# A change to a kernel

A Trainium2 kernel in Tile. Each change is traced through the code before it is run; then its result is given, and at the end why.

## The inputs

From the reference program:

~~~python
kernel_name = 'mk_prb_d1_jaxref_r8_0d6f52'
_drawn_inputs = setup_inputs
def setup_inputs(seed: int=0):
    np.random.seed(seed)
    _w = jnp.asarray
    def _L0_attn_setup():
        import jax, jax.numpy as jnp
        import numpy as np
        DIM_IN, DIM_K, DIM_V, N_QUERY = (128, 128, 128, 8)
        def _kaiming_uniform(key, shape):
            fan_in = shape[-2] if len(shape) > 1 else shape[-1]
            gain = 1.0 / np.sqrt(3.0)
            bound = gain * np.sqrt(3.0 / fan_in)
            return jax.random.uniform(key, shape, jnp.float32, -bound, bound)
        key = jax.random.key(seed)
        kx, kq, kk, kv, ko = jax.random.split(key, 5)
        x = jax.random.normal(kx, (4, 256, DIM_IN), dtype=jnp.float32)
        proj_q = _kaiming_uniform(kq, (N_QUERY, DIM_IN, DIM_K))
        proj_k = _kaiming_uniform(kk, (DIM_IN, DIM_K))
        proj_v = _kaiming_uniform(kv, (DIM_IN, DIM_V))
        proj_o = _kaiming_uniform(ko, (N_QUERY, DIM_IN, DIM_V))
        return {'x': x, 'proj_q': proj_q, 'proj_k': proj_k, 'proj_v': proj_v, 'proj_o': proj_o}
    _L0_attn_in = _L0_attn_setup()
    def _L0_ffn_setup():
        import jax, jax.numpy as jnp
        import numpy as np
        A, M, H = (4, 128, 128)
        E, N = (8, 512)
        key = jax.random.key(seed)
        kx, k1, k2 = jax.random.split(key, 3)
        x = jax.random.normal(kx, (A, M, H), dtype=jnp.float32)
        w1 = jax.random.normal(k1, (E, H, N), dtype=jnp.float32) * 0.02
        w2 = jax.random.normal(k2, (E, N, H), dtype=jnp.float32) * 0.02
        return {'x': x, 'w1': w1, 'w2': w2}
    _L0_ffn_in = _L0_ffn_setup()
    _d = {'L0_attn_x': _L0_attn_in['x'], 'L0_attn_proj_q': _L0_attn_in['proj_q'], 'L0_attn_proj_k': _L0_attn_in['proj_k'], 'L0_attn_proj_v': _L0_attn_in['proj_v'], 'L0_attn_proj_o': _L0_attn_in['proj_o'], 'L0_ffn_w1': _L0_ffn_in['w1'], 'L0_ffn_w2': _L0_ffn_in['w2']}
    _x0 = _d['L0_attn_x']
    _d['L0_attn_x'] = jax.random.normal(jax.random.fold_in(jax.random.key(seed), 1), (8, 1024, 128), dtype=_x0.dtype)
    del _x0
    return _d
def setup_inputs(seed=0):
    import zlib
    import numpy as np
    out = dict(_drawn_inputs(seed))
    spreads = {}
    factors = {}
    for name, (base, spread) in spreads.items():
        noise = np.random.default_rng([zlib.crc32(name.encode()), seed]).standard_normal(out[name].shape)
        drawn = base * np.exp(spread * noise) if base else spread * noise
        out[name] = jnp.asarray(drawn.astype(out[name].dtype))
    for name, factor in factors.items():
        out[name] = (out[name] * factor).astype(out[name].dtype)
    return out
~~~

## The kernel

This version passes the check below.

~~~python
from collections import deque
from contextlib import ExitStack
import concourse.bass as bass
import concourse.tile as tile
from concourse import mybir
from concourse.bass import ts
from concourse.masks import make_identity
from concourse._compat import with_exitstack
F32 = mybir.dt.float32
AF = mybir.ActivationFunctionType
ALU = mybir.AluOpType
AX = mybir.AxisListType
PSUM = bass.MemoryType.PSUM
@with_exitstack
def kernel_body(
    ctx: ExitStack,
    tc: tile.TileContext,
    x: bass.AP,
    proj_q: bass.AP,
    proj_k: bass.AP,
    proj_v: bass.AP,
    proj_o: bass.AP,
    w1: bass.AP,
    w2: bass.AP,
    out: bass.AP,
):
    nc = tc.nc
    P = 128
    EPS = 1e-5
    B, S, D = x.shape
    H = proj_q.shape[0]
    NE, _, NF = w1.shape
    NB = S // P
    GN = 4
    GS = GN * P
    NG = NB // GN
    NFC = NF // P
    Q = 32
    NQ = P // Q
    NC = NB
    assert D == P and S % GS == 0 and NF == GS
    const = ctx.enter_context(tc.tile_pool(name="const", bufs=1))
    batch = ctx.enter_context(tc.tile_pool(name="batch", bufs=2))
    work = ctx.enter_context(tc.tile_pool(name="work", bufs=2))
    small = ctx.enter_context(tc.tile_pool(name="small", bufs=4))
    ps_sc = ctx.enter_context(tc.tile_pool(name="ps_sc", bufs=2, space=PSUM))
    ps_o = ctx.enter_context(tc.tile_pool(name="ps_o", bufs=2, space=PSUM))
    ps_m = ctx.enter_context(tc.tile_pool(name="ps_m", bufs=2, space=PSUM))
    xs, xns, xnTs, kTs, vs, accs, qTs = {}, {}, {}, {}, {}, {}, {}
    def load_x(b):
        xs[b] = batch.tile([P, NB, D], F32, tag="x", name=f"x_{b}")
        nc.sync.dma_start(xs[b], x[b].rearrange("(c p) d -> p c d", p=P))
    load_x(0)
    wk = const.tile([P, P], F32, tag="wk", name="wk")
    wv = const.tile([P, P], F32, tag="wv", name="wv")
    wq = const.tile([P, H, P], F32, tag="wq", name="wq")
    wo = const.tile([P, H, P], F32, tag="wo", name="wo")
    w1s = const.tile([P, NE, NF], F32, tag="w1s", name="w1s")
    w2s = const.tile([P, NE, NFC, D], F32, tag="w2s", name="w2s")
    nc.sync.dma_start(wk, proj_k)
    nc.sync.dma_start(wq, proj_q.rearrange("h d k -> d h k"))
    nc.sync.dma_start(wv, proj_v)
    nc.sync.dma_start(wo, proj_o.rearrange("h d v -> d h v"))
    nc.sync.dma_start(w1s, w1.rearrange("e h n -> h e n"))
    nc.sync.dma_start(w2s, w2.rearrange("e (c p) h -> p e c h", p=P))
    ident = const.tile([P, P], F32, tag="ident", name="ident")
    make_identity(nc, ident)
    eps = const.tile([P, 1], F32, tag="eps", name="eps")
    nc.gpsimd.memset(eps, EPS)
    woT = const.tile([P, H, P], F32, tag="woT", name="woT")
    w1T = const.tile([P, NE, NFC, P], F32, tag="w1T", name="w1T")
    wf = const.tile([P, P], F32, tag="wf", name="wf")
    def misc(name):
        return ps_m.tile([P, GN, P], F32, tag="misc", name=name)
    def flat(t):
        return t.rearrange("p c x -> p (c x)")
    def out_weights(g):
        def run():
            pt = misc(f"pwo_{g}")
            for c in range(GN):
                nc.tensor.transpose(pt[:, c, :], wo[:, g * GN + c, :], ident)
            nc.scalar.copy(woT[:, ts(g, GN), :], pt)
        return run
    def ffn_weights_t(e):
        def run():
            pt = misc(f"pw1_{e}")
            for c in range(NFC):
                nc.tensor.transpose(pt[:, c, :], w1s[:, e, ts(c, P)], ident)
            nc.scalar.copy(w1T[:, e], pt)
        return run
    def ffn_weights():
        pw = misc("pwf")
        for i in range(NE * NFC):
            e, c = divmod(i, NFC)
            nc.tensor.matmul(
                pw[:, 0, :],
                lhsT=w1T[:, e, c, :],
                rhs=w2s[:, e, c, :],
                start=(i == 0),
                stop=(i == NE * NFC - 1),
            )
        nc.vector.tensor_copy(wf, pw[:, 0, :])
    def ffn(b, g):
        def run():
            pf = misc(f"pf_{b}_{g}")
            for c in range(GN):
                nc.tensor.matmul(
                    pf[:, c, :],
                    lhsT=xnTs[b][:, ts(g * GN + c, P)],
                    rhs=wf,
                    start=True,
                    stop=True,
                )
            a = accs[b][:, ts(g, GN), :]
            nc.vector.tensor_add(a, pf, a)
        return run
    def layernorm(b):
        def run():
            st = small.tile([P, NB, 6], F32, tag="st", name=f"st_{b}")
            mv = small.tile([P, NB, 2], F32, tag="mv", name=f"mv_{b}")
            sd = small.tile([P, NB], F32, tag="sd", name=f"sd_{b}")
            rstd = small.tile([P, NB], F32, tag="rstd", name=f"rstd_{b}")
            for c in range(NB):
                nc.vector.bn_stats(st[:, c, :], xs[b][:, c, :])
                nc.vector.bn_aggr(mv[:, c, :], st[:, c, :])
            nc.scalar.activation(sd, mv[:, :, 1], AF.Sqrt, bias=eps)
            nc.vector.reciprocal(rstd, sd)
            xns[b] = batch.tile([P, NB, D], F32, tag="xn", name=f"xn_{b}")
            for c in range(NB):
                nc.gpsimd.tensor_scalar(
                    xns[b][:, c, :],
                    xs[b][:, c, :],
                    mv[:, c, 0:1],
                    rstd[:, c : c + 1],
                    ALU.subtract,
                    ALU.mult,
                )
            xnTs[b] = batch.tile([P, S], F32, tag="xnT", name=f"xnT_{b}")
            kTs[b] = batch.tile([P, S], F32, tag="kT", name=f"kT_{b}")
            vs[b] = batch.tile([P, NB, P], F32, tag="v", name=f"v_{b}")
            accs[b] = batch.tile([P, NB, D], F32, tag="acc", name=f"acc_{b}")
        return run
    def xn_t(b, g):
        def run():
            pt = misc(f"pxn_{b}_{g}")
            for c in range(GN):
                nc.tensor.transpose(pt[:, c, :], xns[b][:, g * GN + c, :], ident)
            nc.scalar.copy(xnTs[b][:, ts(g, GS)], flat(pt))
        return run
    def keys(b, g):
        def run():
            pk = misc(f"pk_{b}_{g}")
            nc.tensor.matmul(
                flat(pk), lhsT=wk, rhs=xnTs[b][:, ts(g, GS)], start=True, stop=True
            )
            nc.vector.tensor_copy(kTs[b][:, ts(g, GS)], flat(pk))
        return run
    def values(b, g):
        def run():
            pv = misc(f"pv_{b}_{g}")
            for c in range(GN):
                nc.tensor.matmul(
                    pv[:, c, :],
                    lhsT=xnTs[b][:, ts(g * GN + c, P)],
                    rhs=wv,
                    start=True,
                    stop=True,
                )
            nc.scalar.copy(vs[b][:, ts(g, GN), :], pv)
        return run
    def queries(b, h, g):
        def run():
            if g == 0:
                qTs[b, h] = work.tile([P, S], F32, tag="qT", name=f"qT_{b}_{h}")
            pq = misc(f"pq_{b}_{h}_{g}")
            nc.tensor.matmul(
                flat(pq), lhsT=wq[:, h, :], rhs=xnTs[b][:, ts(g, GS)], start=True, stop=True
            )
            nc.scalar.copy(qTs[b, h][:, ts(g, GS)], flat(pq))
        return run
    def prepare(b):
        return (
            [layernorm(b)]
            + [xn_t(b, g) for g in range(NG)]
            + [keys(b, g) for g in range(NG)]
            + [values(b, g) for g in range(NG)]
        )
    steps = [(b, h, n) for b in range(B) for h in range(H) for n in range(NB)]
    groups = [(b, h, g) for b in range(B) for h in range(H) for g in range(NG)]
    es, sums, turned, eTs, oTs, pos = {}, {}, {}, {}, {}, {}
    def logits(i):
        b, h, n = steps[i]
        k, j = divmod(i, GN)
        if j == 0:
            sums[k] = small.tile([P, GN], F32, tag="sums", name=f"sums_{k}")
        pl = ps_sc.tile([P, S], F32, tag="sc", name=f"pl_{i}")
        for g in range(NG):
            nc.tensor.matmul(
                pl[:, ts(g, GS)],
                lhsT=qTs[b, h][:, ts(n, P)],
                rhs=kTs[b][:, ts(g, GS)],
                start=True,
                stop=True,
            )
        nmax = small.tile([P, 1], F32, tag="nmax", name=f"nmax_{i}")
        nc.vector.reduce_max(nmax, pl, AX.X, negate=True)
        es[i] = work.tile([P, S], F32, tag="e", name=f"e_{i}", bufs=3)
        nc.scalar.activation(
            es[i], pl, AF.Exp, bias=nmax, accum_out=sums[k][:, j : j + 1]
        )
    def weights_t(i):
        k, j = divmod(i, GN)
        if j == 0:
            turned[k] = work.tile([P, NQ, NC, GN, Q], F32, tag="turned", name=f"turned_{k}")
        nc.vector.transpose(
            turned[k].rearrange("p k c t q -> p c k t q")[:, :, :, j, :],
            es.pop(i).rearrange("p (c k q) -> p c k q", k=NQ, q=Q),
        )
        if j == GN - 1:
            move_blocks(k)
    def move_blocks(k):
        src = turned.pop(k)
        eTs[k] = work.tile([P, NQ, NC, GN, Q], F32, tag="eT", name=f"eT_{k}")
        for r in range(NQ):
            for d in range(NQ):
                nc.sync.dma_start(eTs[k][ts(d, Q), r], src[ts(r, Q), d])
    def weighted_values(k, part):
        b, h, g = groups[k]
        if part == 0:
            pos[k] = ps_o.tile([P, GS], F32, tag="o", name=f"po_{k}")
        per = NB // GN
        for m in range(part * per, (part + 1) * per):
            nc.tensor.matmul(
                pos[k],
                lhsT=vs[b][:, m, :],
                rhs=eTs[k][:, :, m],
                start=(m == 0),
                stop=(m == NB - 1),
            )
        if part == GN - 1:
            oTs[k] = work.tile([P, GS], F32, tag="oT", name=f"oT_{k}")
            nc.scalar.copy(
                oTs[k].rearrange("v (t r q) -> v r t q", t=GN, q=Q),
                pos.pop(k).rearrange("v (r t q) -> v r t q", r=NQ, q=Q),
            )
            del eTs[k]
    def project_out(k):
        b, h, g = groups[k]
        oT = oTs.pop(k)
        py = misc(f"py_{k}")
        for c in range(GN):
            nc.tensor.matmul(
                py[:, c, :], lhsT=oT[:, ts(c, P)], rhs=woT[:, h, :], start=True, stop=True
            )
        rinv = small.tile([P, GN], F32, tag="rinv", name=f"rinv_{k}")
        nc.vector.reciprocal(rinv, sums.pop(k))
        for c in range(GN):
            a = accs[b][:, g * GN + c, :]
            nc.vector.scalar_tensor_tensor(
                a,
                py[:, c, :],
                rinv[:, c : c + 1],
                xs[b][:, g * GN + c, :] if h == 0 else a,
                ALU.mult,
                ALU.add,
            )
        if h == H - 1:
            nc.sync.dma_start(
                out[b].rearrange("(c p) d -> p c d", p=P)[:, ts(g, GN), :],
                accs[b][:, ts(g, GN), :],
            )
    for task in prepare(0) + [queries(0, 0, g) for g in range(NG)]:
        task()
    tasks = deque([out_weights(g) for g in range(H // GN)])
    tasks.extend(ffn_weights_t(e) for e in range(NE))
    tasks.append(ffn_weights)
    LAG = 2 * GN
    for i in range(len(steps) + LAG + 2):
        if i < len(steps):
            b, h, n = steps[i]
            if n == 0 and h == H // 4 and b + 1 < B:
                load_x(b + 1)
            if n == 0 and h == H // 2 and b + 1 < B:
                tasks.extend(prepare(b + 1))
            if n == 0 and h == 3:
                tasks.extend(ffn(b, g) for g in range(NG))
            if n == 0 and i + NB < len(steps):
                b2, h2, _ = steps[i + NB]
                tasks.extendleft(queries(b2, h2, g) for g in reversed(range(NG)))
            logits(i)
        k, r = divmod(i - (LAG + GN), GN)
        if r == 0 and k >= 0:
            project_out(k)
        elif tasks:
            tasks.popleft()()
        if 0 <= i - 1 < len(steps):
            weights_t(i - 1)
        k, part = divmod(i - LAG, GN)
        if 0 <= k < len(groups):
            weighted_values(k, part)
    assert not tasks and not es and not eTs and not oTs
_INS = [
    "L0_attn_x",
    "L0_attn_proj_q",
    "L0_attn_proj_k",
    "L0_attn_proj_v",
    "L0_attn_proj_o",
    "L0_ffn_w1",
    "L0_ffn_w2",
]
_OUTS = [((8, 1024, 128), "float32")]
def kernel(**inputs):
    import numpy as _np
    import concourse.bacc as _bacc
    import concourse.tile as _tile
    from concourse import mybir as _mybir
    from concourse.bass_utils import run_bass_kernel_spmd as _run
    nc = _bacc.Bacc("TRN2", target_bir_lowering=False, num_devices=1)
    arrays, args = {}, []
    for name in _INS:
        a = _np.ascontiguousarray(inputs[name])
        arrays[f"in_{name}_dram"] = a
        args.append(nc.dram_tensor(f"in_{name}_dram", a.shape, _mybir.dt.from_np(a.dtype), kind="ExternalInput").ap())
    for i, (shape, dtype) in enumerate(_OUTS):
        dt = _mybir.dt.from_np(_np.dtype(dtype))
        args.append(nc.dram_tensor(f"out_{i}_dram", shape, dt, kind="ExternalOutput").ap())
    with _tile.TileContext(nc) as tc:
        kernel_body(tc, *args)
    r = _run(nc, [arrays], core_ids=[0])
    got = tuple(r.results[0][f"out_{i}_dram"] for i in range(len(_OUTS)))
    return got[0]
~~~

## The check

Each version is built for the chip and then run in the instruction-level simulator with its race detector on. The run must end, and the outputs must be finite and agree with the reference within bounds. A version can fail by a data race, a semaphore race, a deadlock, NaN or inf, wrong values, a read of memory that it has not written, or a refusal by the build. The simulator fills memory that was never written with NaN and refuses most reads of bytes that still belong to an earlier tile. Tile gives a tile its slot at its first write; tiles of one tag take their slots in the order in which the code first writes them, while other ready work may be reordered; a deadlock over slots is found when the kernel is built.

## Change 1, to the kernel above

~~~diff
--- before.py
+++ after.py
@@ -1,4 +1,3 @@
-from collections import deque
 from contextlib import ExitStack
 import concourse.bass as bass
 import concourse.tile as tile
@@ -25,7 +24,9 @@
     out: bass.AP,
 ):
     nc = tc.nc
+    ctx.enter_context(tc.manual_schedule())
     P = 128
+    HP = P // 2
     EPS = 1e-5
     B, S, D = x.shape
     H = proj_q.shape[0]
@@ -33,185 +34,198 @@
     NB = S // P
     GN = 4
     GS = GN * P
-    NG = NB // GN
     NFC = NF // P
     Q = 32
     NQ = P // Q
-    NC = NB
-    assert D == P and S % GS == 0 and NF == GS
+    HC = NB // 2
+    assert D == P and S == 2 * GS and NB == 2 * GN and NF == GS and H == 2 * GN
+    assert NE * NFC == 32 and B >= 2
+    NS = B * H * NB
+    LAG = 12
     const = ctx.enter_context(tc.tile_pool(name="const", bufs=1))
     batch = ctx.enter_context(tc.tile_pool(name="batch", bufs=2))
     work = ctx.enter_context(tc.tile_pool(name="work", bufs=2))
+    late = ctx.enter_context(tc.tile_pool(name="late", bufs=1))
     small = ctx.enter_context(tc.tile_pool(name="small", bufs=4))
     ps_sc = ctx.enter_context(tc.tile_pool(name="ps_sc", bufs=2, space=PSUM))
-    ps_o = ctx.enter_context(tc.tile_pool(name="ps_o", bufs=2, space=PSUM))
-    ps_m = ctx.enter_context(tc.tile_pool(name="ps_m", bufs=2, space=PSUM))
-    xs, xns, xnTs, kTs, vs, accs, qTs = {}, {}, {}, {}, {}, {}, {}
-    def load_x(b):
+    ps_acc = ctx.enter_context(tc.tile_pool(name="ps_acc", bufs=1, space=PSUM))
+    def blocks(t):
+        return t.rearrange("p (c d) -> p c d", d=P)
+    def slot(name):
+        return ps_sc.tile([P, S], F32, tag="sc", name=name)
+    xs, xns, xnTs, qTs, vfs = {}, {}, {}, {}, {}
+    def load_x(b, parts):
         xs[b] = batch.tile([P, NB, D], F32, tag="x", name=f"x_{b}")
-        nc.sync.dma_start(xs[b], x[b].rearrange("(c p) d -> p c d", p=P))
-    load_x(0)
-    wk = const.tile([P, P], F32, tag="wk", name="wk")
-    wv = const.tile([P, P], F32, tag="wv", name="wv")
-    wq = const.tile([P, H, P], F32, tag="wq", name="wq")
-    wo = const.tile([P, H, P], F32, tag="wo", name="wo")
-    w1s = const.tile([P, NE, NF], F32, tag="w1s", name="w1s")
-    w2s = const.tile([P, NE, NFC, D], F32, tag="w2s", name="w2s")
-    nc.sync.dma_start(wk, proj_k)
-    nc.sync.dma_start(wq, proj_q.rearrange("h d k -> d h k"))
+        rows = x[b].rearrange("(c p) d -> p c d", p=P)
+        n = NB // parts
+        for i in range(parts):
+            nc.sync.dma_start(xs[b][:, ts(i, n), :], rows[:, ts(i, n), :])
+    def scratch(tag, size, pool=work, bufs=None):
+        return pool.tile([P, size], F32, tag=tag, name=f"scratch_{tag}", bufs=bufs)
+    TURNED = NQ * NB * Q * GN
+    VF = GN * 7 * HC * HP
+    s_q = scratch("turned", TURNED)
+    wk, wq = s_q[:, :P], blocks(s_q[:, P : P + H * P])
+    wkT = s_q[:, (H + 1) * P : (H + 2) * P]
+    wqT = blocks(s_q[:, (H + 2) * P : (2 * H + 2) * P])
+    wkqT = blocks(s_q[:, (H + 1) * P : (H + 3) * P])
+    s_v = scratch("vf", VF, batch)
+    wv, wo = s_v[:, :P], blocks(s_v[:, P : P + H * P])
+    wvT = s_v[:, (H + 1) * P : (H + 2) * P]
+    woT = blocks(s_v[:, (H + 2) * P : (2 * H + 2) * P])
+    w1T = blocks(s_v[:, (2 * H + 2) * P : (2 * H + 2 + NE * NFC) * P])
+    w1s = blocks(scratch("g1", TURNED, bufs=1))
+    w2s = blocks(scratch("g0", TURNED))
+    nc.scalar.dma_start(wk, proj_k)
+    nc.scalar.dma_start(wq[:, :1], proj_q[:1].rearrange("h d k -> d h k"))
+    load_x(0, 2)
+    nc.scalar.dma_start(wq[:, 1:], proj_q[1:].rearrange("h d k -> d h k"))
     nc.sync.dma_start(wv, proj_v)
+    nc.sync.dma_start(
+        w1s.rearrange("p (e c) x -> p e (c x)", e=NE), w1.rearrange("e h n -> h e n")
+    )
     nc.sync.dma_start(wo, proj_o.rearrange("h d v -> d h v"))
-    nc.sync.dma_start(w1s, w1.rearrange("e h n -> h e n"))
-    nc.sync.dma_start(w2s, w2.rearrange("e (c p) h -> p e c h", p=P))
+    nc.sync.dma_start(
+        w2s.rearrange("p (e c) h -> p e c h", e=NE), w2.rearrange("e (c p) h -> p e c h", p=P)
+    )
     ident = const.tile([P, P], F32, tag="ident", name="ident")
     make_identity(nc, ident)
     eps = const.tile([P, 1], F32, tag="eps", name="eps")
     nc.gpsimd.memset(eps, EPS)
-    woT = const.tile([P, H, P], F32, tag="woT", name="woT")
-    w1T = const.tile([P, NE, NFC, P], F32, tag="w1T", name="w1T")
+    warm = const.tile([P, 2], F32, tag="warm", name="warm")
+    nc.scalar.activation(warm[:, 0:1], eps, AF.Sqrt)
+    sel = const.tile([P, 3, P], F32, tag="sel", name="sel")
+    nc.gpsimd.memset(sel, 0.0)
+    lo, hi = slice(0, HP), slice(HP, P)
+    for k, rows, cols in (
+        (0, lo, lo),
+        (0, hi, lo),
+        (0, hi, hi),
+        (1, lo, hi),
+        (1, hi, hi),
+        (2, lo, hi),
+        (2, hi, lo),
+    ):
+        nc.gpsimd.tensor_copy(sel[rows, k, cols], ident[rows, rows])
+    wqk = const.tile([P, H, P], F32, tag="wqk", name="wqk")
+    wvo = const.tile([P, H, P], F32, tag="wvo", name="wvo")
     wf = const.tile([P, P], F32, tag="wf", name="wf")
-    def misc(name):
-        return ps_m.tile([P, GN, P], F32, tag="misc", name=name)
-    def flat(t):
-        return t.rearrange("p c x -> p (c x)")
-    def out_weights(g):
-        def run():
-            pt = misc(f"pwo_{g}")
-            for c in range(GN):
-                nc.tensor.transpose(pt[:, c, :], wo[:, g * GN + c, :], ident)
-            nc.scalar.copy(woT[:, ts(g, GN), :], pt)
-        return run
-    def ffn_weights_t(e):
-        def run():
-            pt = misc(f"pw1_{e}")
-            for c in range(NFC):
-                nc.tensor.transpose(pt[:, c, :], w1s[:, e, ts(c, P)], ident)
-            nc.scalar.copy(w1T[:, e], pt)
-        return run
-    def ffn_weights():
-        pw = misc("pwf")
-        for i in range(NE * NFC):
-            e, c = divmod(i, NFC)
+    moments = const.tile([P, B, NB, 2], F32, tag="moments", name="moments")
+    rstd = const.tile([P, B, NB], F32, tag="rstd", name="rstd")
+    def transposed(dst, srcs, name, engine=None):
+        pt = blocks(slot(name))
+        for c, src in enumerate(srcs):
+            nc.tensor.transpose(pt[:, c, :], src, ident)
+        nc.scalar.copy(dst, pt[:, : len(srcs), :])
+    def wqk_product(first, n):
+        pt = blocks(slot(f"pwqk_{first}"))
+        for c in range(n):
             nc.tensor.matmul(
-                pw[:, 0, :],
-                lhsT=w1T[:, e, c, :],
-                rhs=w2s[:, e, c, :],
-                start=(i == 0),
-                stop=(i == NE * NFC - 1),
-            )
-        nc.vector.tensor_copy(wf, pw[:, 0, :])
-    def ffn(b, g):
-        def run():
-            pf = misc(f"pf_{b}_{g}")
-            for c in range(GN):
-                nc.tensor.matmul(
-                    pf[:, c, :],
-                    lhsT=xnTs[b][:, ts(g * GN + c, P)],
-                    rhs=wf,
-                    start=True,
-                    stop=True,
-                )
-            a = accs[b][:, ts(g, GN), :]
-            nc.vector.tensor_add(a, pf, a)
-        return run
-    def layernorm(b):
-        def run():
-            st = small.tile([P, NB, 6], F32, tag="st", name=f"st_{b}")
-            mv = small.tile([P, NB, 2], F32, tag="mv", name=f"mv_{b}")
-            sd = small.tile([P, NB], F32, tag="sd", name=f"sd_{b}")
-            rstd = small.tile([P, NB], F32, tag="rstd", name=f"rstd_{b}")
-            for c in range(NB):
-                nc.vector.bn_stats(st[:, c, :], xs[b][:, c, :])
-                nc.vector.bn_aggr(mv[:, c, :], st[:, c, :])
-            nc.scalar.activation(sd, mv[:, :, 1], AF.Sqrt, bias=eps)
-            nc.vector.reciprocal(rstd, sd)
-            xns[b] = batch.tile([P, NB, D], F32, tag="xn", name=f"xn_{b}")
-            for c in range(NB):
-                nc.gpsimd.tensor_scalar(
-                    xns[b][:, c, :],
-                    xs[b][:, c, :],
-                    mv[:, c, 0:1],
-                    rstd[:, c : c + 1],
-                    ALU.subtract,
-                    ALU.mult,
-                )
-            xnTs[b] = batch.tile([P, S], F32, tag="xnT", name=f"xnT_{b}")
-            kTs[b] = batch.tile([P, S], F32, tag="kT", name=f"kT_{b}")
-            vs[b] = batch.tile([P, NB, P], F32, tag="v", name=f"v_{b}")
-            accs[b] = batch.tile([P, NB, D], F32, tag="acc", name=f"acc_{b}")
-        return run
-    def xn_t(b, g):
-        def run():
-            pt = misc(f"pxn_{b}_{g}")
-            for c in range(GN):
-                nc.tensor.transpose(pt[:, c, :], xns[b][:, g * GN + c, :], ident)
-            nc.scalar.copy(xnTs[b][:, ts(g, GS)], flat(pt))
-        return run
-    def keys(b, g):
-        def run():
-            pk = misc(f"pk_{b}_{g}")
+                pt[:, c, :], lhsT=wqT[:, first + c, :], rhs=wkT, start=True, stop=True
+            )
+        nc.scalar.copy(wqk[:, first : first + n, :], pt[:, :n, :])
+    def wvo_product():
+        pt = slot("pwvo")
+        for g in range(2):
             nc.tensor.matmul(
-                flat(pk), lhsT=wk, rhs=xnTs[b][:, ts(g, GS)], start=True, stop=True
-            )
-            nc.vector.tensor_copy(kTs[b][:, ts(g, GS)], flat(pk))
-        return run
-    def values(b, g):
-        def run():
-            pv = misc(f"pv_{b}_{g}")
-            for c in range(GN):
-                nc.tensor.matmul(
-                    pv[:, c, :],
-                    lhsT=xnTs[b][:, ts(g * GN + c, P)],
-                    rhs=wv,
-                    start=True,
-                    stop=True,
-                )
-            nc.scalar.copy(vs[b][:, ts(g, GN), :], pv)
-        return run
-    def queries(b, h, g):
-        def run():
-            if g == 0:
-                qTs[b, h] = work.tile([P, S], F32, tag="qT", name=f"qT_{b}_{h}")
-            pq = misc(f"pq_{b}_{h}_{g}")
-            nc.tensor.matmul(
-                flat(pq), lhsT=wq[:, h, :], rhs=xnTs[b][:, ts(g, GS)], start=True, stop=True
-            )
-            nc.scalar.copy(qTs[b, h][:, ts(g, GS)], flat(pq))
-        return run
-    def prepare(b):
-        return (
-            [layernorm(b)]
-            + [xn_t(b, g) for g in range(NG)]
-            + [keys(b, g) for g in range(NG)]
-            + [values(b, g) for g in range(NG)]
-        )
-    steps = [(b, h, n) for b in range(B) for h in range(H) for n in range(NB)]
-    groups = [(b, h, g) for b in range(B) for h in range(H) for g in range(NG)]
-    es, sums, turned, eTs, oTs, pos = {}, {}, {}, {}, {}, {}
-    def logits(i):
-        b, h, n = steps[i]
-        k, j = divmod(i, GN)
-        if j == 0:
-            sums[k] = small.tile([P, GN], F32, tag="sums", name=f"sums_{k}")
-        pl = ps_sc.tile([P, S], F32, tag="sc", name=f"pl_{i}")
-        for g in range(NG):
-            nc.tensor.matmul(
-                pl[:, ts(g, GS)],
-                lhsT=qTs[b, h][:, ts(n, P)],
-                rhs=kTs[b][:, ts(g, GS)],
+                pt[:, ts(g, GS)],
+                lhsT=wvT,
+                rhs=woT[:, ts(g, GN), :],
                 start=True,
                 stop=True,
             )
+        nc.scalar.copy(wvo, blocks(pt))
+    def ffn_weights():
+        pw = slot("pwf")[:, :P]
+        n = NE * NFC
+        for i in range(n):
+            nc.tensor.matmul(
+                pw, lhsT=w1T[:, i, :], rhs=w2s[:, i, :], start=(i == 0), stop=(i == n - 1)
+            )
+        nc.scalar.copy(wf, pw)
+    def row_stats(src, b, chunks):
+        st = small.tile([P, len(chunks), 6], F32, tag="st", name=f"st_{b}_{chunks[0]}")
+        for i, c in enumerate(chunks):
+            nc.vector.bn_stats(st[:, i, :], src[:, c, :])
+            nc.vector.bn_aggr(moments[:, b, c, :], st[:, i, :])
+    def row_scale(b0, b1, c0=0, c1=NB):
+        r = rstd[:, b0:b1, c0:c1]
+        nc.scalar.activation(r, moments[:, b0:b1, c0:c1, 1], AF.Sqrt, bias=eps)
+        nc.vector.reciprocal(r, r)
+    def normalize(b, engine, chunks):
+        if b not in xns:
+            xns[b] = batch.tile([P, NB, D], F32, tag="xn", name=f"xn_{b}")
+        for c in chunks:
+            engine.tensor_scalar(
+                xns[b][:, c, :],
+                xs[b][:, c, :],
+                moments[:, b, c, 0:1],
+                rstd[:, b, c : c + 1],
+                ALU.subtract,
+                ALU.mult,
+            )
+    def xn_t(b):
+        pt = slot(f"pxn_{b}")
+        xnTs[b] = batch.tile([P, S], F32, tag="xnT", name=f"xnT_{b}")
+        for g in range(2):
+            for c in range(g * GN, (g + 1) * GN):
+                nc.tensor.transpose(pt[:, ts(c, P)], xns[b][:, c, :], ident)
+            nc.scalar.copy(xnTs[b][:, ts(g, GS)], pt[:, ts(g, GS)])
+        del xns[b]
+    def both_halves(dst, lhsT, rhs, start=True, stop=True):
+        for half in range(2):
+            r = ts(half, HP)
+            nc.tensor.matmul(dst[r], lhsT=lhsT[:, r], rhs=rhs, start=start, stop=stop)
+    def queries(u, parts=1):
+        b, h = divmod(u, H)
+        qTs[u] = work.tile([P, S], F32, tag="qT", name=f"qT_{u}")
+        pq = slot(f"pq_{u}")
+        for g in range(2):
+            both_halves(pq[:, ts(g, GS)], wqk[:, h, :], xnTs[b][:, ts(g, GS)])
+            if parts == 2:
+                nc.scalar.copy(qTs[u][:, ts(g, GS)], pq[:, ts(g, GS)])
+        if parts == 1:
+            nc.scalar.copy(qTs[u], pq)
+    def values(s, c):
+        b, k = divmod(s, 2)
+        if c == 0:
+            vfs[s] = batch.tile([P, GN, 7, HC, HP], F32, tag="vf", name=f"vf_{s}")
+        vf = vfs[s]
+        pv = slot(f"pv_{s}_{c}")
+        for g in range(2):
+            both_halves(
+                pv[:, ts(g, GS)], xnTs[b][:, ts(c + g * HC, P)], wvo[:, ts(k, GN), :]
+            )
+        v = pv.rearrange("p (g h j x) -> p g h j x", g=2, h=GN, j=2)
+        b11, b12, b21, b22 = v[:, 0, :, 0], v[:, 0, :, 1], v[:, 1, :, 0], v[:, 1, :, 1]
+        t1, t2, t3, t4 = vf[:, :, 4, c], vf[:, :, 5, c], vf[:, :, 6, c], vf[:, :, 3, c]
+        nc.scalar.copy(vf[:, :, 0, c], b11)
+        nc.scalar.copy(vf[:, :, 1:3, c], v[:, 1])
+        nc.vector.tensor_sub(t1, b12, vf[:, :, 0, c])
+        nc.vector.tensor_sub(t3, b22, b12)
+        nc.vector.tensor_sub(t2, b22, t1)
+        nc.vector.tensor_sub(t4, b21, t2)
+    sums, es, turned, g0s, g1s, f1s, f4s = {}, {}, {}, {}, {}, {}, {}
+    def logits(i):
+        u, n = divmod(i, NB)
+        pl = slot(f"pl_{i}")
+        for g in range(2):
+            both_halves(
+                pl[:, ts(g, GS)], qTs[u][:, ts(n, P)], xnTs[u // H][:, ts(g, GS)]
+            )
         nmax = small.tile([P, 1], F32, tag="nmax", name=f"nmax_{i}")
         nc.vector.reduce_max(nmax, pl, AX.X, negate=True)
-        es[i] = work.tile([P, S], F32, tag="e", name=f"e_{i}", bufs=3)
-        nc.scalar.activation(
-            es[i], pl, AF.Exp, bias=nmax, accum_out=sums[k][:, j : j + 1]
-        )
+        sums[i] = small.tile([P, 1], F32, tag="sums", name=f"sums_{i}")
+        es[i] = work.tile([P, S], F32, tag="e", name=f"e_{i}")
+        nc.scalar.activation(es[i], pl, AF.Exp, bias=nmax, accum_out=sums[i])
+    def divide(i):
+        rinv = small.tile([P, 1], F32, tag="rinv", name=f"rinv_{i}")
+        nc.vector.reciprocal(rinv, sums.pop(i))
+        nc.scalar.mul(es[i], es[i], rinv)
     def weights_t(i):
         k, j = divmod(i, GN)
         if j == 0:
-            turned[k] = work.tile([P, NQ, NC, GN, Q], F32, tag="turned", name=f"turned_{k}")
+            turned[k] = work.tile([P, NQ, NB, GN, Q], F32, tag="turned", name=f"turned_{k}")
         nc.vector.transpose(
             turned[k].rearrange("p k c t q -> p c k t q")[:, :, :, j, :],
             es.pop(i).rearrange("p (c k q) -> p c k q", k=NQ, q=Q),
@@ -220,85 +234,204 @@
             move_blocks(k)
     def move_blocks(k):
         src = turned.pop(k)
-        eTs[k] = work.tile([P, NQ, NC, GN, Q], F32, tag="eT", name=f"eT_{k}")
+        u, g = divmod(k, 2)
+        dst = work.tile(
+            [P, 2, NQ, HC, GN * Q], F32, tag=f"g{g}", name=f"g{g}_{u}", bufs=2 - g
+        )
+        (g1s if g else g0s)[u] = dst
         for r in range(NQ):
             for d in range(NQ):
-                nc.sync.dma_start(eTs[k][ts(d, Q), r], src[ts(r, Q), d])
-    def weighted_values(k, part):
-        b, h, g = groups[k]
-        if part == 0:
-            pos[k] = ps_o.tile([P, GS], F32, tag="o", name=f"po_{k}")
-        per = NB // GN
-        for m in range(part * per, (part + 1) * per):
+                nc.sync.dma_start(
+                    dst[ts(d, Q), :, r],
+                    src[ts(r, Q), d].rearrange("p (a c) t q -> p a c (t q)", a=2),
+                )
+    def form(name, u):
+        return work.tile([P, NQ, HC, GN * Q], F32, tag="f", name=f"{name}_{u}")
+    def sum_early(u):
+        f1s[u] = form("f1", u)
+        nc.gpsimd.tensor_add(f1s[u], g0s[u][:, 0], g0s[u][:, 1])
+    def sums_late(u, engine):
+        x1, x2, y1, y2 = g0s[u][:, 0], g0s[u][:, 1], g1s[u][:, 0], g1s[u][:, 1]
+        engine.tensor_sub(x1, y1, x1)
+        engine.tensor_sub(x2, f1s[u], y1)
+        f4s[u] = form("f4", u)
+        engine.tensor_sub(f4s[u], y2, x2)
+    accs = {}
+    def pair(u, j):
+        b, h = divmod(u, H)
+        if h == 0 and j == 0:
+            accs[b] = [
+                ps_acc.tile([P, GS], F32, tag=f"acc{k}", name=f"acc{k}_{b}") for k in range(4)
+            ]
+        vf = vfs[u // GN]
+        x1, x2 = g0s[u][:, 0], g0s[u][:, 1]
+        if j < 2:
+            acc, first, last = 3, 0, 1
+            halves = ((x2, 3, j), (x2, 3, j + 2))
+        else:
+            acc, c = divmod(j - 2, HC)
+            first, last = acc * HC + 2, acc * HC + 5
+            if acc == 0:
+                halves = ((g1s[u][:, 1], 1, c), (g1s[u][:, 0], 0, c))
+            elif acc == 1:
+                halves = ((f1s[u], 4, c), (x1, 6, c))
+            else:
+                halves = ((f4s[u], 2, c), (x2, 5, c))
+        for half, (w, f, c) in enumerate(halves):
             nc.tensor.matmul(
-                pos[k],
-                lhsT=vs[b][:, m, :],
-                rhs=eTs[k][:, :, m],
-                start=(m == 0),
-                stop=(m == NB - 1),
-            )
-        if part == GN - 1:
-            oTs[k] = work.tile([P, GS], F32, tag="oT", name=f"oT_{k}")
-            nc.scalar.copy(
-                oTs[k].rearrange("v (t r q) -> v r t q", t=GN, q=Q),
-                pos.pop(k).rearrange("v (r t q) -> v r t q", r=NQ, q=Q),
-            )
-            del eTs[k]
-    def project_out(k):
-        b, h, g = groups[k]
-        oT = oTs.pop(k)
-        py = misc(f"py_{k}")
-        for c in range(GN):
+                accs[b][acc][ts(half, HP)],
+                lhsT=vf[:, u % GN, f, c, :],
+                rhs=w[:, :, c, :],
+                start=(h == 0 and j == first),
+                stop=(h == H - 1 and j == last),
+            )
+    ends = {}
+    def in_order(t):
+        return t.rearrange("p (r t q) -> p t r q", r=NQ, q=Q)
+    def by_query(t):
+        return t.rearrange("p (t r q) -> p t r q", t=GN, q=Q)
+    def collect(b, k):
+        acc = in_order(accs[b][k])
+        if k == 3:
+            ends[b] = [late.tile([P, GS], F32, tag=f"end{n}", name=f"end{n}_{b}") for n in range(4)]
+        e, g, j, m = (by_query(t) for t in ends[b])
+        if k == 3:
+            nc.scalar.copy(j[lo], acc[lo])
+            nc.scalar.copy(m[hi], acc[hi])
+        elif k == 0:
+            nc.scalar.copy(e, acc)
+        elif k == 1:
+            nc.scalar.copy(m[lo], acc[lo])
+            nc.vector.tensor_add(j[hi], acc[hi], e[hi])
+        else:
+            nc.scalar.copy(g[hi], acc[hi])
+            nc.vector.tensor_add(g[lo], acc[lo], m[lo])
+            nc.vector.tensor_add(j[hi], acc[hi], j[hi])
+            del accs[b]
+    def rows_out(b):
+        po = slot(f"po_{b}")
+        e, g, j, m = ends.pop(b)
+        for c in range(NB):
+            terms = ((j, 0), (m, 2)) if c < GN else ((e, 0), (g, 1))
             nc.tensor.matmul(
-                py[:, c, :], lhsT=oT[:, ts(c, P)], rhs=woT[:, h, :], start=True, stop=True
-            )
-        rinv = small.tile([P, GN], F32, tag="rinv", name=f"rinv_{k}")
-        nc.vector.reciprocal(rinv, sums.pop(k))
-        for c in range(GN):
-            a = accs[b][:, g * GN + c, :]
-            nc.vector.scalar_tensor_tensor(
-                a,
-                py[:, c, :],
-                rinv[:, c : c + 1],
-                xs[b][:, g * GN + c, :] if h == 0 else a,
-                ALU.mult,
-                ALU.add,
-            )
-        if h == H - 1:
-            nc.sync.dma_start(
-                out[b].rearrange("(c p) d -> p c d", p=P)[:, ts(g, GN), :],
-                accs[b][:, ts(g, GN), :],
-            )
-    for task in prepare(0) + [queries(0, 0, g) for g in range(NG)]:
-        task()
-    tasks = deque([out_weights(g) for g in range(H // GN)])
-    tasks.extend(ffn_weights_t(e) for e in range(NE))
-    tasks.append(ffn_weights)
-    LAG = 2 * GN
-    for i in range(len(steps) + LAG + 2):
-        if i < len(steps):
-            b, h, n = steps[i]
-            if n == 0 and h == H // 4 and b + 1 < B:
-                load_x(b + 1)
-            if n == 0 and h == H // 2 and b + 1 < B:
-                tasks.extend(prepare(b + 1))
-            if n == 0 and h == 3:
-                tasks.extend(ffn(b, g) for g in range(NG))
-            if n == 0 and i + NB < len(steps):
-                b2, h2, _ = steps[i + NB]
-                tasks.extendleft(queries(b2, h2, g) for g in reversed(range(NG)))
+                po[:, ts(c, P)], lhsT=xnTs[b][:, ts(c, P)], rhs=wf, start=True, stop=False
+            )
+            for n, (t, k) in enumerate(terms):
+                nc.tensor.matmul(
+                    po[:, ts(c, P)],
+                    lhsT=t[:, ts(c % GN, P)],
+                    rhs=sel[:, k, :],
+                    start=False,
+                    stop=(n == 1),
+                )
+        nc.vector.tensor_add(xs[b], blocks(po), xs[b])
+    def store(b):
+        nc.sync.dma_start(out[b].rearrange("(c p) d -> p c d", p=P), xs.pop(b))
+    CA, CB = range(GN), range(GN, NB)
+    row_stats(xs[0], 0, CA)
+    row_scale(0, 1, 0, GN)
+    row_stats(xs[0], 0, CB)
+    normalize(0, nc.vector, CA)
+    row_scale(0, 1, GN, NB)
+    normalize(0, nc.vector, CB)
+    nc.scalar.activation(warm[:, 1:2], eps, AF.Exp)
+    transposed(wkqT, [wk, wq[:, 0]], "pwk")
+    wqk_product(0, 1)
+    xn_t(0)
+    queries(0, 2)
+    def w1_part(k):
+        transposed(w1T[:, ts(k, 8)], [w1s[:, 8 * k + c] for c in range(8)], f"pw1_{k}")
+    early = {
+        0: [lambda: transposed(wqT[:, 1:], [wq[:, h] for h in range(1, H)], "pwq")],
+        1: [lambda: wqk_product(1, H - 1)],
+        2: [lambda: queries(1)],
+        3: [lambda: w1_part(0)],
+        4: [lambda: w1_part(1)],
+        5: [lambda: w1_part(2)],
+        6: [lambda: w1_part(3), lambda: transposed(one(wvT), [wv], "pwv")],
+        7: [lambda: transposed(woT, [wo[:, h] for h in range(H)], "pwo")],
+        8: [wvo_product],
+        9: [lambda: values(0, 0), lambda: values(0, 1)],
+        10: [lambda: values(0, 2), ffn_weights],
+        11: [lambda: values(0, 3)],
+    }
+    def one(t):
+        return t.rearrange("p (c x) -> p c x", c=1)
+    PAIRS = (2, 1, 2, 2)
+    stat_rows = {}
+    stat_order = [(b, c) for b in range(2, B) for c in range(0, NB, 2)]
+    def stat_load(b):
+        stat_rows[b] = batch.tile([P, NB, D], F32, tag="xn", name=f"xstat_{b}")
+        nc.sync.dma_start(stat_rows[b], x[b].rearrange("(c p) d -> p c d", p=P))
+    def stat_part(b, c):
+        row_stats(stat_rows[b], b, (c, c + 1))
+        if c + 2 == NB:
+            del stat_rows[b]
+    done = 0
+    total = 14 * B * H
+    for i in range(NS + LAG + 8):
+        m = i % GN
+        if i < NS:
             logits(i)
-        k, r = divmod(i - (LAG + GN), GN)
-        if r == 0 and k >= 0:
-            project_out(k)
-        elif tasks:
-            tasks.popleft()()
-        if 0 <= i - 1 < len(steps):
+        if 0 <= i - 1 < NS:
             weights_t(i - 1)
-        k, part = divmod(i - LAG, GN)
-        if 0 <= k < len(groups):
-            weighted_values(k, part)
-    assert not tasks and not es and not eTs and not oTs
+        if i < NS:
+            divide(i)
+        v, n = divmod(i - LAG, NB)
+        if n == 6 and 0 <= v + 1 < B * H:
+            sum_early(v + 1)
+        if i >= LAG:
+            for _ in range(PAIRS[m]):
+                if done < total:
+                    pair(*divmod(done, 14))
+                    done += 1
+            if n == 0 and v < B * H:
+                sums_late(v, nc.gpsimd if v + 1 < B * H else nc.vector)
+        for task in early.get(i, ()):
+            task()
+        if i % NB == 0 and i > 0 and i // NB + 1 < B * H:
+            queries(i // NB + 1)
+        if i % NB == GN and i >= LAG:
+            s, r = divmod(i + 20, 32)
+            if s < 2 * B:
+                values(s, r // NB)
+        b, r = divmod(i + 45, H * NB)
+        if b > 0 and b < B:
+            if r == 0:
+                load_x(b, 1)
+            elif r == 10:
+                normalize(b, nc.gpsimd, range(NB))
+            elif r == 19:
+                xn_t(b)
+        if i == 8:
+            stat_load(1)
+        if 12 <= i < 16:
+            stat_part(1, 2 * (i - 12))
+        if i == 17:
+            row_scale(1, 2)
+        p, r = divmod(i - 40, 4)
+        if 0 <= p < B - 2 and r == 0:
+            stat_load(p + 2)
+        k = i - 43
+        if 0 <= k < len(stat_order):
+            stat_part(*stat_order[k])
+        if k == len(stat_order):
+            row_scale(2, B)
+        b, r = divmod(i - 69, H * NB)
+        if 0 <= b < B:
+            if r == 0:
+                collect(b, 3)
+            elif r == 3:
+                collect(b, 0)
+            elif r == 5:
+                collect(b, 1)
+            elif r == 7:
+                collect(b, 2)
+            elif r == 9:
+                rows_out(b)
+            elif r == 12:
+                store(b)
+    assert done == total and not ends and not xs
 _INS = [
     "L0_attn_x",
     "L0_attn_proj_q",
~~~

### Trace

Step 1. The diff in order, without judgement.
- `tc.manual_schedule()` is entered, and the `deque` task queue goes.
- The pools become `const`, `batch`, `work`, `late` (bufs=1), `small`, `ps_sc` (tag `sc`, 4 KiB, two slots) and `ps_acc` (`acc0`..`acc3`, one bank each).
- Raw weights live in scratch tiles on the tags `turned`, `vf`, `g1` and `g0`, which later tiles reuse.
- `wqk`, `wvo` and `wf` are weight products; `sel` holds three selection matrices.
- `values` builds seven blocks per head in `vf`; `sum_early`, `sums_late` and `pair` form a Strassen-Winograd product; `collect` and `rows_out` combine it.
- LayerNorm statistics are loaded ahead through tag `xn`; the main loop has new lags.

Step 2. PSUM space. `sc` is 1024 fp32 = 4096 B, two banks, times two slots = 4 banks. `acc0`..`acc3` take 4 banks. The total is 8 of 8, which fits.

Step 3. SBUF space per partition, in bytes.
- const: ident 512, eps 32, warm 32, sel 1536, wqk 4096, wvo 4096, wf 512, moments 512, rstd 256: 11584.
- batch, two slots each: x 8192, xn 8192, xnT 8192, vf 4*7*4*64*4 = 28672 twice = 57344: 81920.
- work: turned 16384 twice, g0 16384 twice, g1 16384 once, f 8192 twice, qT 8192, e 8192: 114688.
- late: 4 * 2048 = 8192. small: st 4*96 = 384, and nmax, sums and rinv 128 each: 768.

The sum is 217152. The Trainium skill's SBUF page gives trn2 224 KiB active less 16 KiB of descriptor scratch, 212992 B. The sum is 4160 B above that. Does any tag vanish? All pools stay open in `ctx`, and each tag is written, so none does. On these figures the allocation does not fit; whether this builder's limit is exactly that figure is not printed.

Step 4. Scratch reuse. `s_q` holds `turned` slot 0 and `turned[0]` takes slot 1. `turned[1]` comes at i=5, after the last read of `wqT`/`wkT` in `early[1]`. `w1s` in the only `g1` slot is last read by `w1_part(3)` at i=6, and `g1[0]` is written at i=8. `w2s` is read at i=10, and `g0[1]` arrives at i=12. `s_v` is read until i=10 (`w1T`), and `vf_1` is first written at i=12. Scratch widths: `s_v` needs 50*128 = 6400 of 7168, and `s_q` 18*128 = 2304 of 4096. `one` is defined before the loop calls the lambda that names it. These close.

Step 5. The steady loop. Seven pairs per four steps give 14 per head. For u=0: i=12 j=0,1; i=13 j=2; i=14 j=3,4; i=15 j=5,6; i=16 j=7,8; i=17 j=9; i=18 j=10,11; i=19 j=12,13. `sums_late(0)` follows j=0,1 at i=12, so `x2` is read in its original form there and rewritten after. `g1[1]` at i=16 comes after j=5, the last use of `g1[0]`. `sum_early(1)` at i=18 reuses the slot of `f1[0]`, last read at j=9. `g0[2]` at i=20 follows j=13. No slot cycle appears in the order written.

Step 6. Batch turn. For b=1: load i=19, `row_scale(1, 2)` i=17, normalize i=29, `xn_t` i=38, `values(2,0)` i=44, just after `vf_0`'s last pair at i=43; `queries(8)` i=56. Statistics tiles: `xstat_2` at 40 takes the slot read last at i=15, `xstat_3` at 44 that of `xn_1`, read at 38; the last part is at i=66 and `row_scale(2, B)` at i=67, before i=93. At the output end, acc3 is collected at 69 and next written at 76; acc2 is collected at 76 and next written at 82. `store(0)` at 81 precedes `load_x(2)` at 83. The last store is at i=529 of 532, so the assertion holds.

Step 7. Arithmetic. With A11=y1, A12=y2, A21=x1, A22=x2, the code forms S1=x1+x2, S3=y1-x1, S2=S1-y1, S4=y2-S2, and T1, T3, T2 and minus T4. `e` through `sel` 0 gives P1+P2 and P1; `g` through `sel` 1 adds P3+P5+P6. `j` and `m` give P1+P6+P7 with P4 or P5. These match Winograd's formulas, with the second query half in chunks 4..7.

Step 8. Accumulation bits. `pair` opens each half with `start` at its first j. Halves sit on partitions 0-63 and 64-127, hence in different quadrants, and no other group shares the bank, so no bits of an open sum are cleared. `rows_out` finishes each 128-column group before the next start. This closes.

Step 9. Operands in `values`. `pv = slot(...)` is PSUM, and `b11, b12, b21, b22` are all views of it. The lines in turn:
- `nc.vector.tensor_sub(t1, b12, vf[:, :, 0, c])`: one PSUM input and one SBUF input, legal.
- `nc.vector.tensor_sub(t3, b22, b12)`: both inputs are views of `pv`, both in PSUM.
- `tensor_sub(t2, b22, t1)` and `tensor_sub(t4, b21, t2)`: one PSUM input each.

Does any rule allow the second? The Trainium skill's PSUM page says a VectorE instruction may take at most one tensor input from PSUM, and that with two the chip reads the second as zeros without an error. So it is illegal; unrefused, T3 would be B22 and the outputs would be wrong. The neighbouring `t1` takes B11 from its SBUF copy, and B22 has such a copy in `vf[:, :, 2, c]`, unused here. This runs first at i=9, and on every `values` call.

Step 10. Other operands. `collect` adds one PSUM and one SBUF input with equal start partitions. GpSimd work (`sum_early`, `sums_late`, `normalize`, `sel`) stays in SBUF. `rows_out` adds PSUM `po` to SBUF `xs`. These are legal.

Step 11. Weighing. Ordering, slot turnover and algebra hold up. Two things speak against the build: the two-PSUM-input subtraction, certain on every schedule, and an SBUF sum 4160 B over the stated usable size. Both are met while building. If the operand rule were not enforced there, wrong values would be next. The forecast is a refusal by the build.

Verdict before the run: the build refuses it (chance of passing: 15 in 100).

### Result

The version was refused by the build.

~~~text
AssertionError: tensor_tensor: in0 and in1 cannot both be in PSUM; an instruction reads at most one non-scalar input from PSUM (copy one to SBUF first)
  line 461, in kernel: kernel_body(tc, *args)
  line 391, in kernel_body: task()
  line 354, in <lambda>: 9: [lambda: values(0, 0), lambda: values(0, 1)],
  line 205, in values: nc.vector.tensor_sub(t3, b22, b12)
~~~

## Trying a fix

Step 9 found this fault: the message's line 205, `nc.vector.tensor_sub(t3, b22, b12)`, reached from `values(0, 0)` at line 354, has both `in0` and `in1` in `pv`. The repair must supply one from SBUF; `vf[:, :, 2, c]` already holds B22.

~~~diff
--- before.py
+++ after.py
@@ -203,5 +203,5 @@
         nc.scalar.copy(vf[:, :, 1:3, c], v[:, 1])
         nc.vector.tensor_sub(t1, b12, vf[:, :, 0, c])
-        nc.vector.tensor_sub(t3, b22, b12)
+        nc.vector.tensor_sub(t3, vf[:, :, 2, c], b12)
         nc.vector.tensor_sub(t2, b22, t1)
         nc.vector.tensor_sub(t4, b21, t2)
~~~

The copy of `v[:, 1]` into `vf[:, :, 1:3, c]` precedes the subtraction and puts B22 in block 2, so the value is unchanged and only `b12` is read from PSUM. No tile or byte is added. The refusal may have hidden the space question: 217152 B of SBUF against 212992 B on the stated figures. The builder's exact limit is not printed, so a second refusal remains the main risk. Chance of passing: 64 in 100.

The patched version was refused by the build.

~~~text
ValueError: Not enough space for pool "late" with 8 kb per partition, max_allocated=0 in MemoryType.SB. There was 4.53125 kb per partition left
  Pool allocated at kernel.py:48
  line 461, in kernel: kernel_body(tc, *args)
~~~

### A second try, on top of the first

The first patch removed the operand fault; the SBUF shortage of step 3, hidden behind it, now shows. Pool `late` asks for 8 kb, the four `end` tiles of 2048 B, and 4.53125 kb (4640 B) is left. Likely `small`, opened later, still needs its 768 B: 4320 B short in all. The change set this off with `late`. The repair needs space idle from `collect(b, 3)` at i=64b+69 to `rows_out(b)` at 64b+78. Both 4096 B slots of `xn` are: the last `stat_part` is at i=66, `xn_t(b + 1)` reads its tile at 64b+38, and `normalize(b + 2, ...)` first writes at 64b+93. Packing two ends into each takes exactly 8192 B and needs no new pool; cutting `qT` to one slot frees only 4096 B.

~~~diff
--- before.py
+++ after.py
@@ -46,5 +46,4 @@
     batch = ctx.enter_context(tc.tile_pool(name="batch", bufs=2))
     work = ctx.enter_context(tc.tile_pool(name="work", bufs=2))
-    late = ctx.enter_context(tc.tile_pool(name="late", bufs=1))
     small = ctx.enter_context(tc.tile_pool(name="small", bufs=4))
     ps_sc = ctx.enter_context(tc.tile_pool(name="ps_sc", bufs=2, space=PSUM))
@@ -294,5 +293,7 @@
         acc = in_order(accs[b][k])
         if k == 3:
-            ends[b] = [late.tile([P, GS], F32, tag=f"end{n}", name=f"end{n}_{b}") for n in range(4)]
+            jm = batch.tile([P, 2, GS], F32, tag="xn", name=f"jm_{b}")
+            eg = batch.tile([P, 2, GS], F32, tag="xn", name=f"eg_{b}")
+            ends[b] = [eg[:, 0], eg[:, 1], jm[:, 0], jm[:, 1]]
         e, g, j, m = (by_query(t) for t in ends[b])
         if k == 3:
~~~

With `late` gone, 4640 B remain for the 768 B of `small`, so the space should suffice. `jm` is first written at i=64b+69 and `eg` at 64b+72, in the order of their creation, and `rows_out` reads both before the next `normalize`. The new risk is a slot wait on `xn`, but every earlier use comes first in program order. A further fault behind the two refusals remains possible, since no run has reached the simulator. Chance of passing: 82 in 100.

The patched version passed the check.

The run confirms that the two patches together build and pass the check; the patched version was not run on a chip. The patch cures both faults and keeps the Winograd product. It gives up the separate space of `late`: the `end` tiles now share the `xn` slots with the statistics and LayerNorm tiles, so Tile orders those uses. It shows no exact allocator limit, and the `xn` hunks were not tested apart from the operand hunk.

## Why change 1 failed

Two rules decide the case. A VectorE instruction may take at most one tensor input from PSUM, which the build's message and the Trainium skill's PSUM page both state. Before the change, `nc.vector.tensor_add(a, pf, a)` paired PSUM with SBUF, and `scalar_tensor_tensor` read only `py` from PSUM.

The second rule is the allocator's: every open pool must fit in a partition together, each tag counting its largest tile times its `bufs`, whatever the lifetimes. Without `offset=`, two tiles of open pools whose uses never meet still cost two places unless they share a tag of one pool. Before the change `const`, `batch`, `work` and `small` came to 63520 + 49152 + 90112 + 1664 = 204448 B, and the kernel built. The change brought the sum to 217152 B. Moving the ends to `xn` brings it to 208960 B.

On a chip. The build refuses this version, so no program exists and nothing reaches a chip.

The trace in hindsight. Steps 3 and 9 decided it, and both hold: step 9 named the operand fault and its SBUF copy, and step 3 the excess of space. The runs settle step 11's doubt: both are refused while building, the operand first.

Step 3 left the builder's limit open. `const`, `batch` and `work` recount to 208192 B; with the 4640 B that the second message leaves, and if only those three were counted by then, the room is 212832 B, 160 B below step 3's figure. That is an inference, as no message prints the limit. The patched version's 208960 B is below both.

To carry over. When a change gives a Vector instruction more than one tensor input, trace each input back to its pool and confirm that at most one is in PSUM, whether they are views of one tile or of different tiles. An SBUF copy made for a neighbouring line does not cover an instruction that still names the PSUM view. Sum all pools as well: an excess found on paper stays a fault after the first refusal is mended.
